# Two-branch attention with group and instance normalization over sixteen samples

A Trainium2 kernel in raw Bass, and a series of changes to it. Each change is traced through the code, then its result is given.

The kernel runs 16 samples, each cut into 4 blocks of 512 columns with 4 slots per block, and its engines work on neighbouring blocks at once. SyncE loads and stores. ScalarE splits operands into `F32R` high parts and copies PSUM out, VectorE forms the low parts, row maxima, sums and statistics, and the tensor engine multiplies split pairs in three passes (high by high, high by low, low by high). GpSimd adds the two branches and does part of the normalization. Scores and attention values share the four banks of `s_ps`, projections use `pj_ps`, and the other branch uses `l0_ps`. Ordering between engines is by hand-written semaphores, most of whose targets `count(n, per, i)` derives from sample and step.

## The inputs

The reference program's inputs, by name, type and shape:

~~~text
x: float32 [16, 256, 2048]
ctx_4096: float32 [16, 256, 2048]
mask_Bx1x4096_ff1: float32 [16, 1, 2048]
L0_xattn_Wq: float32 [256, 256]
L0_xattn_bq: float32 [256]
L0_xattn_Wk: float32 [256, 256]
L0_xattn_bk: float32 [256]
L0_xattn_Wv: float32 [256, 256]
L0_xattn_bv: float32 [256]
L0_xattn_Wo: float32 [256, 256]
L0_xattn_bo: float32 [256]
L0_xattn_gn_w: float32 [256]
L0_xattn_gn_b: float32 [256]
L1_xattn_W_in: float32 [768, 256]
L1_xattn_b_in: float32 [768]
L1_xattn_W_out: float32 [256, 256]
L1_xattn_b_out: float32 [256]
~~~

## The kernel

This version passes the check below. Parts that the changes do not touch are left out, as marked.

~~~python
import concourse.bass as bass
from concourse import mybir
from contextlib import ExitStack
F32 = mybir.dt.float32
F32R = mybir.dt.float32r
BF16 = mybir.dt.bfloat16
ALU = mybir.AluOpType
ACT = mybir.ActivationFunctionType
AX = mybir.AxisListType
P = 128
SAMPLES, E, L = 16, 256, 2048
HEADS, CHUNK, DH = 8, 64, 32
HALVES = E // P
BT = 512
BLOCKS = L // BT
PAIRS = BT // P
SLOTS = BLOCKS * PAIRS
HP = HEADS // 2
QUADS = BLOCKS // 2
EPS = 1e-5
UPPER = ((0, 0), (0, 1), (1, 1))
W_HALF = 2 * HALVES * E
NEG = -1e9
SCALE0 = 1.0 / E ** 0.5
SCALE1 = 1.0 / DH ** 0.5
OFF_HEAD = -3e38
Q_W, K_W, V_W, O_W = range(4)
C_IDENT, C_HEAD, C_RESID, C_MEAN, C_NEG = 0, P, 2 * P, 2 * P + 2 * E, 3 * P + 2 * E
C_ALL = C_NEG + P
V_BQ0, V_BV0, V_BO0, V_GW, V_GB, V_BQ1, V_BK1, V_BV1, V_BO1 = range(9)
S_GRAM = (1, 2, 4, 5)
S_HL, S_HLT, S_SUM, S_T1, S_SC, S_U, S_M, S_X, S_MX = 5, 6, 7, 8, 9, 10, 11, 11, 12
S_TAIL = 12
BEHIND_VALUES = (1, 3)
IN_SAMPLE = {(3, 0): 1}
IN_FIRST = {(0, 0): 4, (0, 1): 4, (1, 0): 4, (1, 1): 4, (2, 0): 4, (2, 1): 4}
X1_ORDER = ((0, 0), (2, 0), (3, 0), (0, 1), (1, 1), (2, 1), (3, 1))
T_Z, T_STORE = 3, (10, 12, 13, 14)
def build(nc, x, ctx, ctx_t, mask, w0, w1, cols, bk0, consts, out):
# ... lines 40 to 44 left out
    with es:
        def sb(name, shape, dt=F32):
            return es.enter_context(nc.sbuf_tensor(name, shape, dt))
        def sem(name):
            return es.enter_context(nc.semaphore(name))
# ... lines 50 to 69 left out
        att_hi = sb("att_hi", [P, HALVES, BT], F32R)
        att_lo = sb("att_lo", [P, HALVES, BT], F32R)
        q_s = sb("q_s", [P, HALVES, BT])
        k_s = sb("k_s", [P, HALVES, BT])
        v_s = sb("v_s", [P, 2, PAIRS, E])
        blocked = sb("blocked", [P, 2, QUADS, P])
        prob = sb("prob", [P, 2, HP, QUADS, HALVES, P])
        prob_t = sb("prob_t", [P, HP, QUADS, HALVES, 2, CHUNK])
        row_max = sb("row_max", [P, 2, 2, 2 * HEADS])
        row_sum = sb("row_sum", [P, 2, 2, 2 * HEADS])
# ... lines 80 to 102 left out
        o_rstd = sb("o_rstd", [P, 1])
        carrier = sb("carrier", [P, 4])
        power = sb("power", [P, HALVES])
        gn = sb("gn", [P, 2, HALVES])
        z_stats = sb("z_stats", [P, HALVES, BLOCKS, 6])
        z_mv = sb("z_mv", [P, HALVES, 2])
        z_var = sb("z_var", [P, HALVES])
        z_rstd = sb("z_rstd", [P, HALVES])
        z_neg_mean = sb("z_neg_mean", [P, HALVES])
        z_neg_shift = sb("z_neg_shift", [P, HALVES])
        s_ps = es.enter_context(nc.psum_tensor("s_ps", [P, HP, QUADS, HALVES, 2, CHUNK], F32))
        pt_ps = s_ps[:, :, :, :, :, :].rearrange("p i f g c k -> p i f g (c k)")
        av_ps = s_ps[:, 0:2].rearrange("p c f g e k -> p c (f g e k)").rearrange("p c (g j q) -> p c g j q", g=HALVES, j=PAIRS)
        pj_ps = [es.enter_context(nc.psum_tensor(f"pj_ps{i}", [P, 512], F32)) for i in range(2)]
        l0_ps = [es.enter_context(nc.psum_tensor(f"l0_ps{i}", [P, 512], F32)) for i in range(2)]
        wqk_in = [sem("wq_in"), sem("wk_in")]
        wvo_in, cols_in, consts_in, w0_in = sem("wvo_in"), sem("cols_in"), sem("consts_in"), sem("w0_in")
        zeros_set, banks_open, mask_set = sem("zeros_set"), sem("banks_open"), sem("mask_set")
        consts_done = sem("consts_done")
        w_hi_done = sem("w_hi_done")
        w_lo_done = sem("w_lo_done")
        c1_ready, head_ones = sem("c1_ready"), sem("head_ones")
        y_in = [sem(f"y_in{i}") for i in range(2)]
        yt_in = [sem(f"yt_in{i}") for i in range(2)]
        x_in = [sem(f"x_in{i}") for i in range(2)]
        mask_b_in = [sem(f"mask_b_in{i}") for i in range(BLOCKS)]
        y_hi_done, y_lo_done = sem("y_hi_done"), sem("y_lo_done")
        yt_hi_done, yt_lo_done = sem("yt_hi_done"), sem("yt_lo_done")
        x_hi_done, x_lo_done = sem("x_hi_done"), sem("x_lo_done")
        blocked_done = sem("blocked_done")
        scores_ready, max_done, shifted = sem("scores_ready"), sem("max_done"), sem("shifted")
        exp_done, sum_done, inv_done = sem("exp_done"), sem("sum_done"), sem("inv_done")
# ... lines 135 to 150 left out
        c1_done = sem("c1_done")
        z_done, z_stats_done, z_step, z_norm_step, z_rstd_done, z_norm_done = (
            sem("z_done"), sem("z_stats_done"), sem("z_step"), sem("z_norm_step"), sem("z_rstd_done"), sem("z_norm_done"))
        z_tail, final_done = sem("z_tail"), sem("final_done")
        z_pool, x1_tail, x1_own, z_neg_step, final_act, result_act = sem("z_pool"), sem("x1_tail"), sem("x1_own"), sem("z_neg_step"), sem("final_act"), sem("result_act")
        stored = [sem(f"stored{i}") for i in range(BLOCKS)]
        def count(n, per, i, inc=1):
            return n * (per * inc) + (i + 1) * inc
        def exists(n, per, i):
            return not isinstance(n, int) or n * per + i >= 0
        def att_parts(n, b):
            if BLOCKS * n + b == BLOCKS * SAMPLES - 1:
                parts = yt_hl[:, :, :, :].rearrange("p l a c -> p (l a c)").rearrange("p (a i t) -> p a i t", a=2, i=HALVES)
                return parts[:, 0], parts[:, 1]
            return att_hi, att_lo
        def x_parts(n, q):
            if n == SAMPLES - 1 and q in (1, 2):
                return y_hi[:, q - 1], y_lo[:, q - 1]
            return x_hi, x_lo
        def over_samples(eng, body):
            for n in range(SAMPLES):
                body(n, n == 0, n == SAMPLES - 1)
        block = es.enter_context(nc.Block())
        @block.sync
        def _(sp):
            def load_y(n, b):
                if exists(n, 4, b - 2):
                    sp.wait_ge(y_hi_done, count(n, 4, b - 2))
                if exists(n, 4, b - 2):
                    sp.wait_ge(y_lo_done, count(n, 4, b - 2))
                sp.dma_start(y_raw[:, b % 2], y_d[n + b // 4][:, :, (b % 4) * BT:(b % 4 + 1) * BT]).then_inc(y_in[b % 2], 16)
            def load_yt(n, q):
                if exists(n, 4, q - 2):
                    sp.wait_ge(yt_hi_done, count(n, 4, q - 2))
                if exists(n, 4, q - 2):
                    sp.wait_ge(yt_lo_done, count(n, 4, q - 2))
                sp.dma_start(yt_raw[:, q % 2], yt_d[n + q // 4][:, (q % 4) * PAIRS:(q % 4 + 1) * PAIRS, :]).then_inc(yt_in[q % 2], 16)
            def load_x(n, q):
                if exists(n, 4, q - 2):
                    sp.wait_ge(x_hi_done, count(n, 4, q - 2))
                if exists(n, 4, q - 2):
                    sp.wait_ge(x_lo_done, count(n, 4, q - 2))
                sp.dma_start(x_raw[:, q % 2], x_d[n + q // 4][:, :, (q % 4) * BT:(q % 4 + 1) * BT]).then_inc(x_in[q % 2], 16)
            def load_mask_b(n, b):
                if exists(n, 8, 2 * (b - 4) + 1):
                    sp.wait_ge(u_done, count(n, 8, 2 * (b - 4) + 1))
                sp.dma_start(mask_b[:, b % 4], mask[n + b // 4][:, (b % 4) * BT:(b % 4 + 1) * BT].to_broadcast([P, BT])).then_inc(mask_b_in[b % 4], 16)
            def store(n, q):
                if n == SAMPLES - 2 and q >= 2:
                    sp.wait_ge(final_act, q - 1)
                elif q == 1:
                    sp.wait_ge(result_act, n + 1)
                else:
                    sp.wait_ge(final_done, count(n, 3, (0, 1, 1, 2)[q]))
                sp.dma_start(out_d[n][:, :, q * BT:(q + 1) * BT], o_sb[:, :, q * BT:(q + 1) * BT]).then_inc(stored[q], 16)
            w_raw = u_sb[:, :, :].rearrange("p h t -> p (h t)")
            load_y(0, 0)
            for i in range(2):
                sp.dma_start(w_raw[:, i * W_HALF // 2:(i + 1) * W_HALF // 2], w1[:, i * W_HALF // 2:(i + 1) * W_HALF // 2]).then_inc(wqk_in[i], 16)
            sp.dma_start(col[:, :, :], cols).then_inc(cols_in, 16)
            sp.dma_start(w_raw[:, W_HALF:2 * W_HALF], w1[:, W_HALF:2 * W_HALF]).then_inc(wvo_in, 16)
            load_mask_b(0, 0)
            sp.dma_start(cst[:, :], consts).then_inc(consts_in, 16)
            load_y(0, 1)
            load_yt(0, 0)
            load_yt(0, 1)
            sp.dma_start(w0_sb[:, :, :, :], w0).then_inc(w0_in, 16)
            sp.dma_start(bk_row[:, :], bk0.to_broadcast([P, E])).then_inc(w0_in, 16)
            load_mask_b(0, 1)
            load_y(0, 2)
            load_x(0, 0)
            load_x(0, 1)
            def values_done(n, b):
                if exists(n, 4, b):
                    sp.wait_ge(av_ready, count(n, 4, b))
            def body(n, first, last):
                for s in range(SLOTS):
                    b, j = divmod(s, PAIRS)
                    if not first and s in T_STORE:
                        store(n - 1, T_STORE.index(s))
# ... lines 231 to 248 left out
            def store_half(q, o):
                sp.dma_start(out_d[SAMPLES - 1][:, o, q * BT:(q + 1) * BT], o_sb[:, o, q * BT:(q + 1) * BT]).then_inc(stored[q], 16)
# ... lines 251 to 265 left out
        def _(pe):
            mm = nc.tensor.matmul
            def three_pass(dst, parts, halved=0):
                todo = [(lh[a], rh[c]) for lh, rh in parts for a, c in ((0, 0), (0, 1), (1, 0))]
                for i, (lhs, rhs) in enumerate(todo):
                    for cut in (slice(0, 256), slice(256, 512)) if 1 <= i <= halved else (slice(None),):
                        last = mm(dst[:, cut], lhs, rhs[:, cut], start=i == 0, stop=i == len(todo) - 1)
                return last
            def halved(n, b, o):
                if n == 0:
                    return IN_FIRST.get((b, o), 0)
                return IN_SAMPLE.get((b, o), 0)
# ... lines 278 to 316 left out
            def wpair(which, i, o0, on):
                return w1_hi[:, which, i, o0:o0 + on], w1_lo[:, which, i, o0:o0 + on]
            def qk(n, b, which, g, weights_late=False):
                bank = g
                if which == Q_W and g == 0:
                    pe.wait_ge(y_hi_done, count(n, 4, b))
                    pe.wait_ge(y_lo_done, count(n, 4, b))
                    if exists(n, 24, 6 * (b - 1) + 5):
                        pe.wait_ge(qkv_copied, count(n, 24, 6 * (b - 1) + 5))
                elif which == Q_W:
                    if exists(n, 8, 2 * (b - 3) + 1):
                        pe.wait_ge(u_done, count(n, 8, 2 * (b - 3) + 1))
                else:
                    pe.wait_ge(qkv_copied, count(n, 24, 6 * b + g))
                if weights_late:
                    for i in range(HALVES):
                        mm(pj_ps[bank][:, :], w1_hi[:, which, i, 0:P], y_hi[:, b % 2, i, :], start=i == 0, stop=False)
                        mm(pj_ps[bank][:, :], w1_hi[:, which, i, 0:P], y_lo[:, b % 2, i, :], start=False, stop=False)
                    pe.wait_ge(w_lo_done, 1)
                    for i in range(HALVES):
                        last = mm(pj_ps[bank][:, :], w1_lo[:, which, i, 0:P], y_hi[:, b % 2, i, :], start=False, stop=i == 1)
                    last.then_inc(qkv_ready, 1)
                else:
                    three_pass(pj_ps[bank][:, :], [(wpair(which, i, g * P, P), (y_hi[:, b % 2, i, :], y_lo[:, b % 2, i, :]))
                                                   for i in range(HALVES)], 4 if n == 0 and 1 <= b < BLOCKS or which == K_W and b == 1 else 0).then_inc(qkv_ready, 1)
            def v(n, b, m):
                pe.wait_ge(qkv_copied, count(n, 24, 6 * b + (2 if m == 0 else 4)))
                for t in range(2):
                    cut = slice((2 * m + t) * P, (2 * m + t + 1) * P)
                    last = three_pass(pj_ps[0][:, t * E:(t + 1) * E],
                                      [((y_hi[:, b % 2, i, cut], y_lo[:, b % 2, i, cut]), wpair(V_W, i, 0, E)) for i in range(HALVES)])
                last.then_inc(qkv_ready, 1)
# ... lines 349 to 379 left out
            def layer0(n, s):
# ... lines 381 to 394 left out
                elif s == S_SC:
                    pe.wait_ge(t1_done, count(n, 1, 0))
                    for i in range(HALVES):
                        for k in range(HALVES):
                            for h in range(4):
                                o = i * P + DH * h
                                mm(l0_ps[0][DH * h:DH * h + DH, P + i * DH:P + (i + 1) * DH], y_sum_b[:, k, :], w0_sb[:, K_W, k, o:o + DH],
                                   start=k == 0, stop=k == 1)
                    for i in range(HALVES):
# ... lines 404 to 428 left out
                for o in range(HALVES):
                    if q == 0 and o == 1:
                        pe.wait_ge(o_bias_done, count(n, 1, 0))
                    if exists(n, 8, 2 * q + o - 2):
                        pe.wait_ge(o_copied, count(n, 8, 2 * q + o - 2))
                    three_pass(l0_ps[o][:, :], [((m_hi[:, i, o * P:(o + 1) * P], m_lo[:, i, o * P:(o + 1) * P]), tuple(x[:, i, :] for x in x_parts(n, q)))
                                                for i in range(HALVES)]).then_inc(mx_ready, 1)
            def mean_over_partitions(n):
                pe.wait_ge(o_aggr, count(n, 1, 0))
                mm(l0_ps[0][:, 0:1], mean_mat, o_mv[:, 0:1], start=True, stop=True).then_inc(mean_ready, 1)
            def variance_over_partitions(n):
                pe.wait_ge(dev_done, count(n, 1, 0))
                mm(l0_ps[0][:, 1:2], mean_mat, o_dev[:, 1:2], start=True, stop=True).then_inc(var_ready, 1)
            pe.wait_ge(zeros_set, 1)
            zeros = prob[:, 0, 0].rearrange("p f g m -> p (f g m)")
            for i in range(HP):
                last = mm(s_ps[:, i % HP].rearrange("p f g c k -> p (f g c k)"), zeros[:, 0:P], zeros, start=True, stop=True)
            last.then_inc(banks_open, 1)
            pe.wait_ge(w_hi_done, 1)
            qk(0, 0, Q_W, 0, weights_late=True)
            qk(0, 0, Q_W, 1)
            pe.wait_ge(w_hi_done, 2)
            pe.wait_ge(w_lo_done, 2)
            for g in range(2):
                qk(0, 0, K_W, g)
            pe.wait_ge(w_hi_done, 3)
            pe.wait_ge(w_lo_done, 3)
            for m in range(2):
                v(0, 0, m)
            pe.wait_ge(cols_in, 16)
            pe.wait_ge(wvo_in, 16)
            w_raw = u_sb[:, :, :].rearrange("p h t -> p (h t)")[:, 0:2 * W_HALF].rearrange("p (w h o) -> p w h o", w=4, h=HALVES)
            for o in range(HALVES):
                for i in range(HALVES):
                    last = mm(l0_ps[0][:, o:o + 1], w_raw[:, O_W, i, o * P:(o + 1) * P], col[:, V_BV1, i:i + 1], start=i == 0, stop=i == 1)
            last.then_inc(c1_ready, 1)
            scores(0, 0)
            pe.wait_ge(w0_in, 2 * 16)
            def body(n, first, last):
                for s in range(S_TAIL if last else SLOTS):
                    b, j = divmod(s, PAIRS)
                    ahead = not (last and b + 1 >= BLOCKS)
                    behind = not (first and b == 0)
                    if j == 0:
                        if behind:
                            transpose(n, b - 1, 0)
                        if ahead:
                            qk(n, b + 1, Q_W, 0)
                        if behind:
                            transpose(n, b - 1, 1)
                        if s == S_MX:
                            layer0_output(n, 0)
                        if ahead:
                            qk(n, b + 1, Q_W, 1)
                        if s == S_GRAM[2]:
                            gram_part(n, 2)
# ... lines 485 to 492 left out
                    elif j == 1:
                        if ahead:
                            qk(n, b + 1, K_W, 0)
                        if s == S_GRAM[0]:
                            gram_part(n, 0)
                        if ahead:
                            qk(n, b + 1, K_W, 1)
                        if s == S_GRAM[3]:
                            gram_part(n, 3)
# ... lines 502 to 544 left out
        def _(act):
            copy = nc.scalar.copy
            def split_y(n, b):
                act.wait_ge(y_in[b % 2], count(n, 2, b // 2, 16))
                if exists(n, 24, 6 * (b - 2) + 5):
                    act.wait_ge(qkv_ready, count(n, 24, 6 * (b - 2) + 5))
                if b % 4 == 0:
                    if exists(n, 1, b // 4 - 1):
                        act.wait_ge(y_sum_done, count(n, 1, b // 4 - 1))
                for i in range(HALVES):
                    last = nc.scalar.activation(y_hi[:, b % 2, i, :], y_raw[:, b % 2, i, :], ACT.Copy,
                                                accum_out=y_sums[:, i, b % 4:b % 4 + 1])
                last.then_inc(y_hi_done, 1)
            def split_yt(n, q):
                act.wait_ge(yt_in[q % 2], count(n, 2, q // 2, 16))
                if exists(n, 4, q - 1):
                    act.wait_ge(gram_ready, count(n, 4, q - 1))
                copy(yt_hl[:, :, 0, :], yt_raw[:, q % 2]).then_inc(yt_hi_done, 1)
            def split_x(n, q):
                act.wait_ge(x_in[q % 2], count(n, 2, q // 2, 16))
                if n == SAMPLES - 1 and q in (1, 2):
                    act.wait_ge(qkv_ready, count(n, 24, 6 * (q + 1) + 5))
                elif n == SAMPLES - 1 and q == 3:
                    act.wait_ge(mx_ready, count(n, 8, 1))
                elif exists(n, 8, 2 * (q - 1) + 1):
                    act.wait_ge(mx_ready, count(n, 8, 2 * (q - 1) + 1))
                copy(x_parts(n, q)[0][:, :, :], x_raw[:, q % 2]).then_inc(x_hi_done, 1)
            def copy_q(n, b, g):
                act.wait_ge(qkv_ready, count(n, 24, 6 * b + g))
                if g == 0:
                    if exists(n, 4, b - 1):
                        act.wait_ge(scores_ready, count(n, 4, b - 1))
                nc.scalar.activation(q_s[:, g, :], pj_ps[g][:, :], ACT.Identity, bias=col[:, V_BQ1, g:g + 1]).then_inc(qkv_copied, 1)
            def copy_k(n, b, g):
                act.wait_ge(qkv_ready, count(n, 24, 6 * b + 2 + g))
                nc.scalar.activation(k_s[:, g, :], pj_ps[g][:, :], ACT.Identity, bias=col[:, V_BK1, g:g + 1]).then_inc(qkv_copied, 1)
            def copy_v(n, b, m):
                act.wait_ge(qkv_ready, count(n, 24, 6 * b + 4 + m))
                if m == 0:
                    if exists(n, 4, b - 2):
                        act.wait_ge(av_ready, count(n, 4, b - 2))
                copy(v_s[:, b % 2, 2 * m:2 * m + 2, :].rearrange("p t o -> p (t o)"), pj_ps[0][:, :]).then_inc(qkv_copied, 1)
            def copy_pt(n, b, e):
                for i in (2 * e, 2 * e + 1):
                    act.wait_ge(transposed, count(n, 16, 4 * b + i))
                    copy(prob_t[:, i].rearrange("p f g h q -> p (f g h q)"), pt_ps[:, i].rearrange("p f g m -> p (f g m)")).then_inc(pt_copied, 1)
            def exponents(n, u):
                act.wait_ge(shifted, count(n, 8, u))
                b, e = divmod(u, 2)
                cut = prob[:, b % 2, 2 * e:2 * e + 2].rearrange("p i f g m -> p (i f g m)")
                nc.scalar.activation(cut, cut, ACT.Exp, scale=SCALE1).then_inc(exp_done, 1)
            def preset_mask(n, u):
                b, e = divmod(u, 2)
                act.wait_ge(blocked_done, count(n, 4, b))
                if not exists(n, 4, b - 1):
                    act.wait_ge(banks_open, 1)
                elif not exists(n, 4, b - 2):
                    act.wait_ge(shifted, count(n, 8, u - 2))
                elif e == 0:
                    act.wait_ge(att_lo_done, count(n, 4, b - 2))
                else:
                    act.wait_ge(pt_copied, count(n, 16, 4 * (b - 2) + 3))
                for i in (2 * e, 2 * e + 1):
                    last = copy(pt_ps[:, i], blocked[:, b % 2].unsqueeze(2).to_broadcast([P, QUADS, HALVES, P]))
                last.then_inc(mask_set, 1)
            def group_normed(n, q):
# ... lines 611 to 616 left out
                last.then_inc(x1_done, 1)
            def copy_att(n, b):
                act.wait_ge(av_ready, count(n, 4, b))
                if BLOCKS * n + b == BLOCKS * SAMPLES - 1:
                    act.wait_ge(gram_ready, count(n, 4, 3))
                elif exists(n, 8, 2 * (b - 1) + 1):
                    act.wait_ge(wout_ready, count(n, 8, 2 * (b - 1) + 1))
                for g in range(HALVES):
                    last = copy(att_parts(n, b)[0][:, g, :].rearrange("p (j c q) -> p c j q", j=PAIRS, c=2), av_ps[:, :, g, :, :])
                last.then_inc(att_hi_done, 1)
            def layer0_exponents(n):
# ... lines 628 to 631 left out
                last.then_inc(a0_exp, 1)
            def copy_output(n, q, halves=(0, 1)):
                if exists(n - 1, 1, 0):
                    act.wait_ge(stored[q], count(n - 1, 1, 0, 16))
                if q == 0:
                    act.wait_ge(o_bias_done, count(n, 1, 0))
                for o in halves:
                    act.wait_ge(mx_ready, count(n, 8, 2 * q + o))
                    nc.scalar.activation(o_sb[:, o, q * BT:(q + 1) * BT], l0_ps[o][:, :], ACT.Identity,
                                         bias=o_bias[:, o:o + 1]).then_inc(o_copied, 1)
            def result(q, o):
                cut = o_sb[:, o, q * BT:(q + 1) * BT]
                return nc.scalar.activation(cut, cut, ACT.Identity, scale=z_rstd[:, o:o + 1], bias=z_neg_shift[:, o:o + 1])
            def normed_half(n, q, o):
                act.wait_ge(o_stats_done, count(n, 8, 2 * q + o))
                cut = o_sb[:, o, q * BT:(q + 1) * BT]
                nc.scalar.activation(cut, cut, ACT.Identity, scale=gn[:, 0, o:o + 1], bias=gn[:, 1, o:o + 1]).then_inc(x1_tail, 1)
            def copy_hl(n):
                act.wait_ge(gram_ready, count(n, 4, 3))
                for i in range(HALVES):
                    last = copy(hl[:, i, :], l0_ps[i][:, E:2 * E])
                last.then_inc(hl_copied, 1)
            def copy_lower(n):
                act.wait_ge(lower_ready, count(n, 1, 0))
                copy(gram[:, 1, 0:P], l0_ps[0][:, E:E + P]).then_inc(gram_done, 1)
            def copy_u0(n):
                act.wait_ge(u0_ready, count(n, 1, 0))
                copy(u0[:, :, :], l0_ps[1][:, :].rearrange("p (i o) -> p i o", i=HALVES)).then_inc(u0_copied, 1)
            w_raw = u_sb[:, :, :].rearrange("p h t -> p (h t)")
            w_hi = w1_hi[:, :, :, :].rearrange("p w h o -> p (w h o)")
            split_y(0, 0)
            for i in range(2):
                act.wait_ge(wqk_in[i], 16)
                cut = slice(i * W_HALF // 2, (i + 1) * W_HALF // 2)
                copy(w_hi[:, cut], w_raw[:, cut]).then_inc(w_hi_done, 1)
            act.wait_ge(wvo_in, 16)
            copy(w_hi[:, W_HALF:2 * W_HALF], w_raw[:, W_HALF:2 * W_HALF]).then_inc(w_hi_done, 1)
            act.wait_ge(cols_in, 16)
            for g in range(2):
                copy_q(0, 0, g)
            split_y(0, 1)
            for g in range(2):
                copy_k(0, 0, g)
            preset_mask(0, 0)
            copy_v(0, 0, 0)
            preset_mask(0, 1)
            copy_v(0, 0, 1)
            split_yt(0, 0)
            act.wait_ge(w0_in, 2 * 16)
            for h in range(4):
                rows = slice(DH * h, DH * h + DH)
                last = nc.scalar.mul(bk_l[rows, :, :], bk_row[rows, :].rearrange("p (i o) -> p i o", i=HALVES)[:, :, rows], float(L))
            last.then_inc(consts_done, 1)
            def body(n, first, last):
                for s in range(S_TAIL if last else SLOTS):
                    b, j = divmod(s, PAIRS)
                    ahead = not (last and b + 1 >= BLOCKS)
                    behind = not (first and b == 0)
                    if j == 0:
                        if behind:
                            copy_pt(n, b - 1, 0)
                        if ahead:
# ... lines 694 to 696 left out
                        if s == S_MX:
                            copy_output(n, 0)
                            split_x(n, 1)
                        if ahead:
                            copy_q(n, b + 1, 1)
# ... lines 702 to 711 left out
                    elif j == 1:
                        if behind:
                            copy_att(n, b - 1)
                        if s == S_MX + 1:
                            copy_output(n, 1)
                        if s == S_MX + 1:
                            split_x(n, 2)
                        if ahead:
                            copy_k(n, b + 1, 0)
# ... lines 721 to 724 left out
                            split_yt(n, 1)
                        if ahead:
                            copy_k(n, b + 1, 1)
                            preset_mask(n, 2 * (b + 1))
                        if s == S_HL:
                            copy_hl(n)
                        if not (last and b + 2 >= BLOCKS):
                            split_y(n, b + 2)
                    elif j == 2:
                        if s == S_SC + 1:
                            layer0_exponents(n)
                        if ahead:
                            copy_v(n, b + 1, 0)
                        if s == S_X - 1:
                            split_x(n, 0)
                            if last:
                                split_x(n, 1)
                        if s == S_MX + 2:
                            split_x(n, 3)
                            copy_output(n, 2)
                            if not last:
                                split_yt(n + 1, 0)
                        if s == S_GRAM[1]:
                            split_yt(n, 2)
                        if not first and s == 2:
                            group_normed(n - 1, 0)
                        if not first and s == 6:
                            group_normed(n - 1, 2)
                            group_normed(n - 1, 3)
                        if s == S_U:
                            copy_u0(n)
                        if ahead:
                            copy_v(n, b + 1, 1)
                        if not first and s == S_U:
                            act.wait_ge(z_norm_done, n)
                            result(1, 0)
                            result(1, 1).then_inc(result_act, 1)
                        if s == S_MX + 2:
                            copy_output(n, 3)
                    else:
                        if s == S_SUM:
                            copy_lower(n)
                        if ahead:
                            exponents(n, 2 * (b + 1))
            over_samples(act, body)
            n = SAMPLES - 1
            def last_result(q):
                act.wait_ge(z_norm_done, n)
                result(q, 0)
                result(q, 1).then_inc(final_act, 1)
            exponents(n, 7)
            last_result(2)
            copy_pt(n, 2, 0)
            copy_pt(n, 2, 1)
            split_x(n, 2)
            copy_output(n, 0)
            last_result(3)
            copy_att(n, 2)
            copy_output(n, 1)
            split_x(n, 3)
            copy_pt(n, 3, 0)
            copy_pt(n, 3, 1)
            copy_output(n, 2)
            copy_output(n, 3)
            copy_att(n, 3)
            act.wait_ge(gn_done, count(n, 1, 0))
            normed_half(n, 0, 0)
            for q, o in X1_ORDER[1:]:
                normed_half(n, q, o)
            act.wait_ge(z_norm_done, n + 1)
            for q in range(BLOCKS):
                result(q, 0).then_inc(final_act, 1)
            act.wait_ge(z_norm_done, n + 2)
            for q in (2, 3):
                result(q, 1).then_inc(final_act, 1)
        @block.vector
        def _(dve):
            tt, stt = nc.vector.tensor_tensor, nc.vector.scalar_tensor_tensor
            def split_y(n, b):
                dve.wait_ge(y_hi_done, count(n, 4, b))
                tt(y_lo[:, b % 2], y_raw[:, b % 2], y_hi[:, b % 2], ALU.subtract).then_inc(y_lo_done, 1)
            def split_yt(n, q):
                dve.wait_ge(yt_hi_done, count(n, 4, q))
                tt(yt_hl[:, :, 1, :], yt_raw[:, q % 2], yt_hl[:, :, 0, :], ALU.subtract).then_inc(yt_lo_done, 1)
            def split_x(n, q):
                dve.wait_ge(x_hi_done, count(n, 4, q))
                hi, lo = x_parts(n, q)
                tt(lo[:, :, :], x_raw[:, q % 2], hi[:, :, :], ALU.subtract).then_inc(x_lo_done, 1)
            def flags(n, b):
                dve.wait_ge(mask_b_in[b % 4], count(n, 1, b // 4, 16))
                if exists(n, 4, b - 2):
                    dve.wait_ge(mask_set, count(n, 8, 2 * (b - 2) + 1))
                for h in range(2):
                    rows = slice(64 * h, 64 * h + 64)
                    last = nc.vector.tensor_scalar(blocked[rows, b % 2], mask_b[rows, b % 4, :].rearrange("p (f h m) -> p f h m", f=QUADS, h=2)[:, :, h, :],
                                                   0.0, NEG / SCALE1, ALU.is_le, ALU.mult)
                last.then_inc(blocked_done, 1)
            def half(t, e):
                return t[:, 2 * e:2 * e + 2].rearrange("p i f g c k -> p (i f g c) k")
            def half_of_prob(b, e):
                return prob[:, b % 2, 2 * e:2 * e + 2].rearrange("p i f g (c k) -> p (i f g c) k", c=2)
            def top(n, u):
                b, e = divmod(u, 2)
                dve.wait_ge(scores_ready, count(n, 4, b))
                nc.vector.tensor_reduce(row_max[:, b % 2, e, :], half(s_ps, e), AX.X, ALU.max).then_inc(max_done, 1)
# ... lines 830 to 832 left out
                if exists(n, 4, b - 2):
                    dve.wait_ge(transposed, count(n, 16, 4 * (b - 2) + 2 * e + 1))
                tt(half_of_prob(b, e), half(s_ps, e), row_max[:, b % 2, e, :].unsqueeze(2).to_broadcast([P, 2 * HEADS, CHUNK]),
                   ALU.subtract).then_inc(shifted, 1)
            def sums(n, u):
                b, e = divmod(u, 2)
                dve.wait_ge(exp_done, count(n, 8, u))
                nc.vector.tensor_reduce(row_sum[:, b % 2, e, :], half_of_prob(b, e), AX.X, ALU.add).then_inc(sum_done, 1)
                dve.wait_ge(sum_done, count(n, 8, u))
                if exists(n, 8, u - 4):
                    dve.wait_ge(probs_done, count(n, 8, u - 4))
                nc.vector.reciprocal(row_inv[:, b % 2, e, :], row_sum[:, b % 2, e, :]).then_inc(inv_done, 1)
            def att_low(n, b):
                dve.wait_ge(att_hi_done, count(n, 4, b))
                for g in range(HALVES):
                    hi, lo = (a[:, g, :].rearrange("p (j c q) -> p c j q", j=PAIRS, c=2) for a in att_parts(n, b))
                    last = tt(lo, av_ps[:, :, g, :, :], hi, ALU.subtract)
                last.then_inc(att_lo_done, 1)
            def branch(n, b, o, bank=1):
                dve.wait_ge(wout_ready, count(n, 8, 2 * b + o))
                stt(out=u_sb[:, o, (b % 4) * BT:(b % 4 + 1) * BT], in0=pj_ps[bank][:, :], scalar=c1[:, o:o + 1], in1=mask_b[:, b % 4, :],
                    op0=ALU.add, op1=ALU.mult).then_inc(u_done, 1)
            def layer0(n, s):
                if s == S_HL:
                    dve.wait_ge(hl_copied, count(n, 1, 0))
                    for i in range(HALVES):
                        last = tt(gram[:, i, i * P:], l0_ps[i][:, i * P:E], hl[:, i, i * P:], ALU.add)
                    last.then_inc(gram_half, 1)
                elif s == S_HLT:
                    dve.wait_ge(hlt_ready, count(n, 1, 0))
                    for i in range(HALVES):
# ... lines 864 to 892 left out
            def stats_of_o(n, q, halves=(0, 1)):
                for o in halves:
                    dve.wait_ge(o_copied, count(n, 8, 2 * q + o))
                    nc.vector.bn_stats(o_stats[:, HALVES * q + o, :], o_sb[:, o, q * BT:(q + 1) * BT]).then_inc(o_stats_done, 1)
            def sum_y(n):
                dve.wait_ge(y_hi_done, count(n, 4, 3))
                nc.vector.tensor_reduce(y_sum[:, :], y_sums[:, :, :], AX.X, ALU.add).then_inc(y_sum_step, 1)
                dve.wait_ge(y_sum_step, count(n, 1, 0))
                nc.vector.tensor_copy(y_sum_b[:, :, :], y_sum[:, :].unsqueeze(2).to_broadcast([P, HALVES, DH])).then_inc(y_sum_done, 1)
            def layer0_inverse(n):
                dve.wait_ge(a0_exp, count(n, 1, 0))
                nc.vector.reciprocal(a0_sum[:, :], a0_sum[:, :]).then_inc(a0_step, 1)
# ... lines 905 to 910 left out
            def group_mean(n):
                dve.wait_ge(o_stats_done, count(n, 8, 7))
                nc.vector.tensor_copy(carrier[:, 0:1], ident[:, 0:1])
                nc.vector.bn_aggr(o_mv[:, :], o_stats[:, :, :].rearrange("p a b -> p (a b)")).then_inc(o_aggr, 1)
# ... lines 915 to 921 left out
            def group_variance(n):
                dve.wait_ge(var_ready, count(n, 1, 0))
                nc.vector.tensor_scalar(o_var[:, :], l0_ps[0][:, 1:2], EPS, None, ALU.add).then_inc(gn_step, 1)
            def stats_of_z(n, q):
                dve.wait_ge(z_done, count(n, 4, q))
                for o in range(HALVES):
                    nc.vector.bn_stats(z_stats[:, o, q, :], o_sb[:, o, q * BT:(q + 1) * BT]).then_inc(z_stats_done, 1)
            def join_half(n, q, o):
# ... lines 930 to 933 left out
                dve.wait_ge(u_done, count(n, 8, 2 * q + o))
                cut = slice(q * BT, (q + 1) * BT)
                tt(o_sb[:, o, cut], o_sb[:, o, cut], u_sb[:, o, cut], ALU.add).then_inc(z_tail, 1)
            def stats_of_half(n, q, o):
                nc.vector.bn_stats(z_stats[:, o, q, :], o_sb[:, o, q * BT:(q + 1) * BT]).then_inc(z_stats_done, 1)
            def stats_half(n, q, o, k):
                dve.wait_ge(z_tail, k)
                stats_of_half(n, q, o)
# ... lines 942 to 952 left out
                    last = nc.vector.bn_aggr(z_mv[:, o, :], z_stats[:, o, :, :].rearrange("p a b -> p (a b)"))
                last.then_inc(z_step, 1)
                dve.wait_ge(z_step, count(n, 1, 0))
                nc.vector.tensor_scalar(z_var[:, :], z_mv[:, :, 1], EPS, None, ALU.add).then_inc(z_norm_step, 1)
                nc.vector.tensor_scalar(z_neg_mean[:, :], z_mv[:, :, 0], -1.0, None, ALU.mult).then_inc(z_neg_step, 1)
            def result(n, q):
                if q == 0:
                    dve.wait_ge(z_norm_done, n + 1)
                for o in range(HALVES):
                    cut = o_sb[:, o, q * BT:(q + 1) * BT]
                    last = nc.vector.tensor_scalar(cut, cut, z_rstd[:, o:o + 1], z_neg_shift[:, o:o + 1], ALU.mult, ALU.add)
                last.then_inc(final_done, 1)
            w_raw = u_sb[:, :, :].rearrange("p h t -> p (h t)")
            w_hi, w_lo = w1_hi[:, :, :, :].rearrange("p w h o -> p (w h o)"), w1_lo[:, :, :, :].rearrange("p w h o -> p (w h o)")
            split_y(0, 0)
            for i, cut in enumerate((slice(0, W_HALF // 2), slice(W_HALF // 2, W_HALF), slice(W_HALF, 2 * W_HALF))):
                dve.wait_ge(w_hi_done, i + 1)
                tt(w_lo[:, cut], w_raw[:, cut], w_hi[:, cut], ALU.subtract).then_inc(w_lo_done, 1)
            flags(0, 0)
            split_y(0, 1)
            split_yt(0, 0)
            dve.wait_ge(consts_in, 16)
            nc.vector.tensor_scalar(head_mask, head_mask, 0.0, None, ALU.is_ge).then_inc(head_ones, 1)
            dve.wait_ge(head_ones, 1)
            dve.wait_ge(c1_ready, 1)
            tt(c1[:, :], l0_ps[0][:, 0:HALVES], col[:, V_BO1, :], ALU.add).then_inc(c1_done, 1)
            dve.wait_ge(c1_done, 1)
            dve.wait_ge(consts_done, 1)
            for e in range(2):
                top(0, e)
                shift(0, e)
            def body(n, first, last):
                for s in range(S_TAIL if last else SLOTS):
                    b, j = divmod(s, PAIRS)
                    ahead = not (last and b + 1 >= BLOCKS)
                    behind = not (first and b == 0)
                    if j == 0:
# ... lines 990 to 1001 left out
                        if s == S_MX:
                            stats_of_o(n, 0)
                            split_x(n, 1)
                        if not first and s == S_T1:
                            stats_of_z(n - 1, 2)
# ... lines 1007 to 1109 left out
            norm_half(n, 1)
            dve.wait_ge(z_norm_done, n + 2)
            for q in range(2):
                cut = o_sb[:, 1, q * BT:(q + 1) * BT]
                nc.vector.tensor_scalar(cut, cut, z_rstd[:, 1:2], z_neg_shift[:, 1:2], ALU.mult, ALU.add).then_inc(final_done, 1)
        @block.gpsimd
        def _(pool):
# ... lines 1117 to 1131 left out
            def join(n, q):
                pool.wait_ge(x1_done, count(n, 4, q))
                pool.wait_ge(u_done, count(n, 8, 2 * q + 1))
                cut = slice(q * BT, (q + 1) * BT)
                nc.gpsimd.tensor_tensor(o_sb[:, :, cut], o_sb[:, :, cut], u_sb[:, :, cut], ALU.add).then_inc(z_done, 1)
            def instance_norm(n):
# ... lines 1138 to 1140 left out
                pool.wait_ge(z_neg_step, count(n, 1, 0))
                nc.gpsimd.tensor_tensor(z_neg_shift[:, :], z_neg_mean[:, :], z_rstd[:, :], ALU.mult).then_inc(z_norm_done, 1)
            def instance_norm_half(n, o):
                cut = slice(o, o + 1)
# ... lines 1145 to 1147 left out
                pool.wait_ge(z_neg_step, n + o + 1)
                nc.gpsimd.tensor_tensor(z_neg_shift[:, cut], z_neg_mean[:, cut], z_rstd[:, cut], ALU.mult).then_inc(z_norm_done, 1)
            nc.gpsimd.memset(prob[:, 0, 0].rearrange("p f g m -> p (f g m)"), 0.0).then_inc(zeros_set, 1)
            nc.gpsimd.memset(power[:, :], -0.5).then_inc(power_set, 1)
# ... lines 1152 to 1174 left out
def kernel(x, ctx_4096, mask_Bx1x4096_ff1, L0_xattn_Wq, L0_xattn_bq, L0_xattn_Wk, L0_xattn_bk, L0_xattn_Wv, L0_xattn_bv,
# ... lines 1176 to 1180 left out
    def halves(w):
        return np.asarray(w).reshape(HALVES, P, -1).transpose(1, 0, 2)
# ... lines 1183 to 1210 left out
    for name, a in given.items():
        arrays[f"in_{name}"] = np.ascontiguousarray(a)
        args[name] = nc.dram_tensor(f"in_{name}", a.shape, mybir.dt.float32, kind="ExternalInput").ap()
    args["out"] = nc.dram_tensor("out_z", (SAMPLES, E, L), mybir.dt.float32, kind="ExternalOutput").ap()
# ... lines 1215 to 1217 left out
~~~

## The check

Each version is built for the chip and then run in the instruction-level simulator with its race detector on. The run must end, and the outputs must be finite and agree with the reference within bounds. A version can fail by a data race (a PSUM bank conflict among them), a semaphore race, a deadlock, NaN or inf, wrong values, a read of memory that it has not written, or a refusal by the build. The simulator fills memory that was never written with NaN and refuses most reads of bytes that still belong to an earlier tile.

## Change 1, to the kernel above

~~~diff
--- before.py
+++ after.py
@@ -737,8 +737,6 @@
                             copy_v(n, b + 1, 0)
                         if s == S_X - 1:
                             split_x(n, 0)
-                            if last:
-                                split_x(n, 1)
                         if s == S_MX + 2:
                             split_x(n, 3)
                             copy_output(n, 2)
@@ -766,25 +764,25 @@
                             copy_lower(n)
                         if ahead:
                             exponents(n, 2 * (b + 1))
+                    if s == S_TAIL - 1 and last:
+                        split_x(n, 1)
             over_samples(act, body)
             n = SAMPLES - 1
-            def last_result(q):
-                act.wait_ge(z_norm_done, n)
+            act.wait_ge(z_norm_done, n)
+            for q in (2, 3):
                 result(q, 0)
                 result(q, 1).then_inc(final_act, 1)
             exponents(n, 7)
-            last_result(2)
+            split_x(n, 2)
+            copy_output(n, 0)
             copy_pt(n, 2, 0)
             copy_pt(n, 2, 1)
-            split_x(n, 2)
-            copy_output(n, 0)
-            last_result(3)
-            copy_att(n, 2)
             copy_output(n, 1)
             split_x(n, 3)
+            copy_att(n, 2)
+            copy_output(n, 2)
             copy_pt(n, 3, 0)
             copy_pt(n, 3, 1)
-            copy_output(n, 2)
             copy_output(n, 3)
             copy_att(n, 3)
             act.wait_ge(gn_done, count(n, 1, 0))
@@ -845,7 +843,7 @@
             def att_low(n, b):
                 dve.wait_ge(att_hi_done, count(n, 4, b))
                 for g in range(HALVES):
-                    hi, lo = (a[:, g, :].rearrange("p (j c q) -> p c j q", j=PAIRS, c=2) for a in att_parts(n, b))
+                    hi, lo = (a[:, g, :].rearrange("p (j c q) -> p c j q", j=PAIRS, c=2) for a in (att_hi, att_lo))
                     last = tt(lo, av_ps[:, :, g, :, :], hi, ALU.subtract)
                 last.then_inc(att_lo_done, 1)
             def branch(n, b, o, bank=1):
~~~

The change moves the last sample's ScalarE `split_x(n, 1)`, reorders ScalarE's closing sequence, and makes `att_low` always use `att_hi` and `att_lo`. Two things are to be checked: whether `att_low` reads and writes, in the final block, the buffers that `copy_att` fills and the output projection reads, and whether every wait in the reordered sequence can be met given the other engines' program order.

For `n` = 15 and `b` = 3 the block index is 63, so `att_parts` returns the two halves of `yt_hl`, and `copy_att` fills the first. The changed `att_low` subtracts `att_hi`, which still holds block 2's high parts, and writes `att_lo`. Its one wait is `att_hi_done` at 64. Behind that stand `copy_att`'s waits: `av_ready` at 64, and `gram_ready` at 64 where the `elif` branch would ask for `wout_ready` at 126. Count 126 is the second output half of block 2's projection, which reads `att_lo`. None of these waits names that projection, so nothing printed in this chain holds the new write behind that read.

The second half of `yt_hl` is also left with context data instead of low parts. That fault shows only when outputs are compared; the race is met at the write.

At the second place, `split_x(n, 1)` needs `qkv_ready` at 378, already awaited by `copy_v(15, 2, 1)`. The hoisted `z_norm_done` wait for 15 repeats the one at `s == S_U`, and `split_x(n, 3)` needs the 122 of `mx_ready` that `copy_output(n, 0)` awaited. None of these orders `att_lo`.

Verdict: it fails with a data race.

Result: the version failed with a data race.

~~~text
RaceCondition: Single-core race (core 0)
WRITE(att_lo) without proper synchronization with prior op READ(att_lo) which is PE instruction #15367, but this WRITE is only synchronized with PE instructions through #15365.
Prior Instruction I-18252 :  PE Matmult out=[dt.float32@pj_ps0_set:[[512, 128], [1, 512]]] in=[dt.float32r@att_lo_set:[[1024, 128], [1, 512]], dt.float32r@w1_hi_set+1664:[[2048, 128], [1, 128]]] start_tensor_calc=False stop_tensor_calc=False tile_size=(128, 128) tile_position=(0, 0) 
Current Instruction I-25855 : DVE TensorTensor wait:S[att_hi_done]>=64 out=[dt.float32r@att_lo_set:[[1024, 128], [64, 2], [128, 4], [1, 64]]] in=[dt.float32@s_ps_set:[[2048, 128], [512, 2], [1, 256]], dt.float32r@att_hi_set:[[1024, 128], [64, 2], [128, 4], [1, 64]]] op=AluOpType.subtract 
~~~

## Change 2, to the kernel above

This one passes the check and is taken as given; a later change starts from it.

~~~diff
--- before.py
+++ after.py
@@ -441,7 +441,7 @@
                 mm(l0_ps[0][:, 1:2], mean_mat, o_dev[:, 1:2], start=True, stop=True).then_inc(var_ready, 1)
             pe.wait_ge(zeros_set, 1)
             zeros = prob[:, 0, 0].rearrange("p f g m -> p (f g m)")
-            for i in range(HP):
+            for i in range(5):
                 last = mm(s_ps[:, i % HP].rearrange("p f g c k -> p (f g c k)"), zeros[:, 0:P], zeros, start=True, stop=True)
             last.then_inc(banks_open, 1)
             pe.wait_ge(w_hi_done, 1)
~~~

## Change 3, on top of change 2

~~~diff
--- before.py
+++ after.py
@@ -115,8 +115,7 @@
         av_ps = s_ps[:, 0:2].rearrange("p c f g e k -> p c (f g e k)").rearrange("p c (g j q) -> p c g j q", g=HALVES, j=PAIRS)
         pj_ps = [es.enter_context(nc.psum_tensor(f"pj_ps{i}", [P, 512], F32)) for i in range(2)]
         l0_ps = [es.enter_context(nc.psum_tensor(f"l0_ps{i}", [P, 512], F32)) for i in range(2)]
-        wqk_in = [sem("wq_in"), sem("wk_in")]
-        wvo_in, cols_in, consts_in, w0_in = sem("wvo_in"), sem("cols_in"), sem("consts_in"), sem("w0_in")
+        wqk_in, wvo_in, cols_in, consts_in, w0_in = sem("wqk_in"), sem("wvo_in"), sem("cols_in"), sem("consts_in"), sem("w0_in")
         zeros_set, banks_open, mask_set = sem("zeros_set"), sem("banks_open"), sem("mask_set")
         consts_done = sem("consts_done")
         w_hi_done = sem("w_hi_done")
@@ -205,8 +204,7 @@
                 sp.dma_start(out_d[n][:, :, q * BT:(q + 1) * BT], o_sb[:, :, q * BT:(q + 1) * BT]).then_inc(stored[q], 16)
             w_raw = u_sb[:, :, :].rearrange("p h t -> p (h t)")
             load_y(0, 0)
-            for i in range(2):
-                sp.dma_start(w_raw[:, i * W_HALF // 2:(i + 1) * W_HALF // 2], w1[:, i * W_HALF // 2:(i + 1) * W_HALF // 2]).then_inc(wqk_in[i], 16)
+            sp.dma_start(w_raw[:, 0:W_HALF], w1[:, 0:W_HALF]).then_inc(wqk_in, 16)
             sp.dma_start(col[:, :, :], cols).then_inc(cols_in, 16)
             sp.dma_start(w_raw[:, W_HALF:2 * W_HALF], w1[:, W_HALF:2 * W_HALF]).then_inc(wvo_in, 16)
             load_mask_b(0, 0)
@@ -447,12 +445,10 @@
             pe.wait_ge(w_hi_done, 1)
             qk(0, 0, Q_W, 0, weights_late=True)
             qk(0, 0, Q_W, 1)
+            for g in range(2):
+                qk(0, 0, K_W, g)
             pe.wait_ge(w_hi_done, 2)
             pe.wait_ge(w_lo_done, 2)
-            for g in range(2):
-                qk(0, 0, K_W, g)
-            pe.wait_ge(w_hi_done, 3)
-            pe.wait_ge(w_lo_done, 3)
             for m in range(2):
                 v(0, 0, m)
             pe.wait_ge(cols_in, 16)
@@ -660,10 +656,8 @@
             w_raw = u_sb[:, :, :].rearrange("p h t -> p (h t)")
             w_hi = w1_hi[:, :, :, :].rearrange("p w h o -> p (w h o)")
             split_y(0, 0)
-            for i in range(2):
-                act.wait_ge(wqk_in[i], 16)
-                cut = slice(i * W_HALF // 2, (i + 1) * W_HALF // 2)
-                copy(w_hi[:, cut], w_raw[:, cut]).then_inc(w_hi_done, 1)
+            act.wait_ge(wqk_in, 16)
+            copy(w_hi[:, 0:W_HALF], w_raw[:, 0:W_HALF]).then_inc(w_hi_done, 1)
             act.wait_ge(wvo_in, 16)
             copy(w_hi[:, W_HALF:2 * W_HALF], w_raw[:, W_HALF:2 * W_HALF]).then_inc(w_hi_done, 1)
             act.wait_ge(cols_in, 16)
@@ -965,7 +959,8 @@
             w_raw = u_sb[:, :, :].rearrange("p h t -> p (h t)")
             w_hi, w_lo = w1_hi[:, :, :, :].rearrange("p w h o -> p (w h o)"), w1_lo[:, :, :, :].rearrange("p w h o -> p (w h o)")
             split_y(0, 0)
-            for i, cut in enumerate((slice(0, W_HALF // 2), slice(W_HALF // 2, W_HALF), slice(W_HALF, 2 * W_HALF))):
+            for i in range(2):
+                cut = slice(i * W_HALF, (i + 1) * W_HALF)
                 dve.wait_ge(w_hi_done, i + 1)
                 tt(w_lo[:, cut], w_raw[:, cut], w_hi[:, cut], ALU.subtract).then_inc(w_lo_done, 1)
             flags(0, 0)
~~~

The change merges the two loads, splits and low-part subtractions of the query and key weights into one each, and renumbers the waits. Two things are to be checked: whether `w_hi_done` and `w_lo_done` at 1 cover all of `w1_hi` and `w1_lo` that the first `Q_W` and `K_W` matmuls read, and whether both at 2 cover what `v` reads.

`W_HALF` is 2 × 2 × 256 = 1024, so the weights lie as `Q_W` 0 to 511, `K_W` 512 to 1023, `V_W` 1024 to 1535 and `O_W` 1536 to 2047. One DMA fills `w_raw[:, 0:W_HALF]` and raises `wqk_in` to 16. ScalarE waits for that 16, copies all 1024 columns and raises `w_hi_done` to 1. VectorE waits for that 1, subtracts over the same 1024 columns and raises `w_lo_done` to 1. The tensor engine waits for `w_hi_done` at 1, and inside `qk(0, 0, Q_W, 0, weights_late=True)` for `w_lo_done` at 1. The second `Q_W` group and both `K_W` groups come after these waits, and both weights are complete by then.

The second copy waits for `wvo_in` at 16, covers columns 1024 to 2047 and raises `w_hi_done` to 2. VectorE's second turn waits for 2, covers the same columns and raises `w_lo_done` to 2. The tensor engine waits for both at 2 ahead of `v(0, 0, m)`, so `V_W` is complete. Two increments on each semaphore meet a largest target of 2, so no wait is left unmet.

Verdict: it passes the check.

Result: the version passed the check.

## Change 4, on top of change 3

~~~diff
--- before.py
+++ after.py
@@ -439,7 +439,7 @@
                 mm(l0_ps[0][:, 1:2], mean_mat, o_dev[:, 1:2], start=True, stop=True).then_inc(var_ready, 1)
             pe.wait_ge(zeros_set, 1)
             zeros = prob[:, 0, 0].rearrange("p f g m -> p (f g m)")
-            for i in range(5):
+            for i in range(HP):
                 last = mm(s_ps[:, i % HP].rearrange("p f g c k -> p (f g c k)"), zeros[:, 0:P], zeros, start=True, stop=True)
             last.then_inc(banks_open, 1)
             pe.wait_ge(w_hi_done, 1)
@@ -667,9 +667,9 @@
             for g in range(2):
                 copy_k(0, 0, g)
             preset_mask(0, 0)
-            copy_v(0, 0, 0)
             preset_mask(0, 1)
-            copy_v(0, 0, 1)
+            for m in range(2):
+                copy_v(0, 0, m)
             split_yt(0, 0)
             act.wait_ge(w0_in, 2 * 16)
             for h in range(4):
~~~

The change returns the opening zero matmuls to `HP` iterations and places ScalarE's `preset_mask(0, 1)` ahead of both initial `copy_v` calls. Two things are to be checked: whether `banks_open` still covers every part of `s_ps` that the two `preset_mask` calls write, and whether `preset_mask(0, 1)` can have its waits met before `copy_v(0, 0, 0)` raises `qkv_copied`.

The loop runs `i` from 0 to 3, and each matmul writes one full slice of 512 fp32 values, so all four banks of `s_ps` are zeroed once. The increment of `banks_open` sits on `i` = 3, and by the Trainium skill's TensorE page matmuls complete in program order. `preset_mask(0, 0)` writes slices 0 and 1 and `preset_mask(0, 1)` slices 2 and 3, each after `banks_open` at 1. Every slice they touch has been opened.

With `b` = 0, `preset_mask(0, 1)` waits only for `blocked_done` at 1 and `banks_open` at 1. The first comes from `flags(0, 0)`, which needs the mask load and, ahead of it on VectorE, `y_hi_done` at 1 and `w_hi_done` at 1 and 2; ScalarE raises all of these before `copy_q`. The second needs only `zeros_set` from GpSimd. Neither needs `qkv_copied`. ScalarE then goes on to `copy_v(0, 0, 0)`, whose `qkv_ready` at 5 comes from `v(0, 0, 0)`. That group needs `qkv_copied` at 3, already reached with `copy_k(0, 0, 0)`, so no circle forms.

Verdict: it passes the check.

Result: the version passed the check.

## Change 5, to the kernel above

~~~diff
--- before.py
+++ after.py
@@ -965,7 +965,8 @@
             w_raw = u_sb[:, :, :].rearrange("p h t -> p (h t)")
             w_hi, w_lo = w1_hi[:, :, :, :].rearrange("p w h o -> p (w h o)"), w1_lo[:, :, :, :].rearrange("p w h o -> p (w h o)")
             split_y(0, 0)
-            for i, cut in enumerate((slice(0, W_HALF // 2), slice(W_HALF // 2, W_HALF), slice(W_HALF, 2 * W_HALF))):
+            for i in range(2):
+                cut = slice(i * W_HALF, (i + 1) * W_HALF)
                 dve.wait_ge(w_hi_done, i + 1)
                 tt(w_lo[:, cut], w_raw[:, cut], w_hi[:, cut], ALU.subtract).then_inc(w_lo_done, 1)
             flags(0, 0)
~~~

The change makes VectorE compute the low weight parts in two subtractions of `W_HALF` columns each, instead of three pieces. Two things are to be checked: whether each `w_hi_done` wait covers all the `w_hi` columns its subtraction reads, and whether `w_lo_done` reaches every value that the tensor engine waits for.

`W_HALF` is 1024. ScalarE still copies three pieces: columns 0 to 511 after `wqk_in[0]`, 512 to 1023 after `wqk_in[1]`, and 1024 to 2047 after `wvo_in`, raising `w_hi_done` to 1, 2 and 3. VectorE's first subtraction now spans columns 0 to 1023 of `w_raw` and `w_hi` but waits for `w_hi_done` at 1. That count stands for the first load and the first copy alone. Columns 512 to 1023 of `u_sb` are filled by the second weight DMA, which raises the semaphore `wk_in`, and no wait on VectorE's path covers it. The read of `u_sb` races with that load, and the read of `w_hi` races with the second copy. The second subtraction, at 2, is one copy short in the same way.

At the second place, `w_lo_done` gets two increments, while the tensor engine still waits for 3 in front of `v(0, 0, m)`. That wait could never be met, `qkv_ready` would stay at 4, and `copy_v(0, 0, 0)` would park at 5. The race comes first, because the first subtraction waits only for the first weight copy.

Verdict: it fails with a data race.

Result: the version failed with a data race.

~~~text
RaceCondition: Single-core race (core 0)
READ(u_sb) without proper synchronization with prior op WRITE(u_sb) that updates wk_in to 16, but this READ only waited on wk_in >= 0. The prior op is SDMA packets on HWDGE queue of SP (qSPDynamicHW) engines 0,1,2,3,4,5,6,7,8,9,10,11,12,13,14,15 (#2 on engine 0).
Prior Instruction I-54 :  SP DMACopy out=[dt.float32@u_sb_set+512:[[4096, 128], [1, 512]]] in=[dt.float32@in_w1_set+512:[[4096, 128], [1, 512]]] queue=qSPDynamicHW mode=Copy oob_is_err=True cce_op=AluOpType.bypass single_packet=False ant_dge_precooked=True  update:S[wk_in]+=16
Current Instruction I-22136 : DVE TensorTensor wait:S[w_hi_done]>=1 out=[dt.float32r@w1_lo_set:[[2048, 128], [1, 1024]]] in=[dt.float32@u_sb_set:[[4096, 128], [1, 1024]], dt.float32r@w1_hi_set:[[2048, 128], [1, 1024]]] op=AluOpType.subtract  update:S[w_lo_done]++1
~~~

## Change 6, to the kernel above

~~~diff
--- before.py
+++ after.py
@@ -447,12 +447,10 @@
             pe.wait_ge(w_hi_done, 1)
             qk(0, 0, Q_W, 0, weights_late=True)
             qk(0, 0, Q_W, 1)
+            for g in range(2):
+                qk(0, 0, K_W, g)
             pe.wait_ge(w_hi_done, 2)
             pe.wait_ge(w_lo_done, 2)
-            for g in range(2):
-                qk(0, 0, K_W, g)
-            pe.wait_ge(w_hi_done, 3)
-            pe.wait_ge(w_lo_done, 3)
             for m in range(2):
                 v(0, 0, m)
             pe.wait_ge(cols_in, 16)
~~~

The change has the tensor engine issue the first block's `K_W` matmuls before its waits for 2, and drops its waits for 3 on `w_hi_done` and `w_lo_done`. Two things are to be checked: whether the `K_W` columns of `w1_hi` and `w1_lo` are complete when `qk` reads them, and whether the `V_W` columns are complete when `v` reads them.

The weight columns run `Q_W` 0 to 511, `K_W` 512 to 1023, `V_W` from 1024. VectorE's three subtractions cover 0 to 511, 512 to 1023 and 1024 to 2047 and raise `w_lo_done` to 1, 2 and 3. When `qk(0, 0, K_W, 0)` is issued, the tensor engine has waited for `w_lo_done` only at 1, inside the first `Q_W` group. The call itself waits for `qkv_copied` at 1, raised by `copy_q(0, 0, 0)`. ScalarE issues that behind all three high copies, in a queue the Trainium skill's PSUM page calls strict FIFO, so `w1_hi` is covered. But `copy_q` waits on nothing that VectorE's second subtraction raises. The third matmul of `three_pass` pairs `w1_lo` of `K_W` with `y_hi`, and nothing orders it after the second subtraction. The read races with that write.

The `V_W` columns of `w1_lo` are the third subtraction's, so the remaining wait for `w_lo_done` at 2 does not cover `v` either. That is a second fault of the same kind. `K_W` is met first because its matmuls precede `v` on the tensor engine.

Verdict: it fails with a data race.

Result: the version failed with a data race.

~~~text
RaceCondition: Single-core race (core 0)
READ(w1_lo) without proper synchronization with prior op WRITE(w1_lo) which is DVE instruction #3, but this READ is only synchronized with DVE instructions through #2.
Prior Instruction I-22136 : DVE TensorTensor wait:S[w_hi_done]>=2 out=[dt.float32r@w1_lo_set+512:[[2048, 128], [1, 512]]] in=[dt.float32@u_sb_set+512:[[4096, 128], [1, 512]], dt.float32r@w1_hi_set+512:[[2048, 128], [1, 512]]] op=AluOpType.subtract  update:S[w_lo_done]++1
Current Instruction I-944 :  PE Matmult out=[dt.float32@pj_ps0_set:[[512, 128], [1, 512]]] in=[dt.float32r@y_hi_set:[[2048, 128], [1, 512]], dt.float32r@w1_lo_set+512:[[2048, 128], [1, 128]]] start_tensor_calc=False stop_tensor_calc=False tile_size=(128, 128) tile_position=(0, 0) 
~~~
